# A change to a kernel

A Trainium2 kernel in Tile for eight cores. Each change is traced through the code before it is run; then its result is given, and at the end why.

## The reference

~~~python
import numpy as np
import jax
import jax.numpy as jnp
def _softmax(x, axis=-1):
    return jax.nn.softmax(x, axis=axis)
def _gelu(x):
    return jax.nn.gelu(x, approximate=True)
def _silu(x):
    return jax.nn.silu(x)
def _sigmoid(x):
    return jax.nn.sigmoid(x)
def _layernorm(x, axis=-1, eps=1e-05):
    m = jnp.mean(x, axis=axis, keepdims=True)
    v = jnp.var(x, axis=axis, keepdims=True)
    return (x - m) / jnp.sqrt(v + eps)
def _scatter_add(tgt, idx, src, axis=0):
    return tgt.at[idx].add(src)
def _segment_sum(src, seg, n):
    return jax.ops.segment_sum(src, seg, n)
kernel_name = 'mk_early_fusion_d1_tok_img256_r4_fdeaf4'
def setup_float32(seed: int=0):
    np.random.seed(seed)
    _w = jnp.asarray
    def _rec_inputs():
        import jax
        import jax.numpy as jnp
        _rk = jax.random.key(0)
        x = -7.10856e-05 + 0.999911 * jax.random.normal(jax.random.fold_in(_rk, 1), (8, 64, 128, 64), jnp.float32)
        txt = -0.000161634 + 0.479995 * jax.random.normal(jax.random.fold_in(_rk, 2), (8, 32, 64), jnp.float32)
        return (x, txt)
    x, txt = _rec_inputs()
    def _L0_tok_setup():
        import jax, jax.numpy as jnp
        import numpy as np
        PATCH_LEN = 16
        STRIDE = 8
        PAD = 8
        key = jax.random.key(0)
        k1, k2 = jax.random.split(key)
        x = jax.random.normal(k1, (32, 64, 128, 64), dtype=jnp.float32)
        in_feat = 64 * (PATCH_LEN // 2 + 1) * 2
        W = jax.random.normal(k2, (64, in_feat), dtype=jnp.float32) * 0.02
        return {'x': x, 'W': W}
    _L0_tok_all = _L0_tok_setup()
    _L0_tok_in = {k: v for k, v in _L0_tok_all.items() if k in ('W',)}
    del _L0_tok_all
    def _L0_attn_setup():
        import jax, jax.numpy as jnp
        import numpy as np
        DIM = 64
        NUM_HEADS = 4
        HEAD_DIM = DIM // NUM_HEADS
        SCALE = HEAD_DIM ** (-0.5)
        key = jax.random.key(0)
        k1, k2, k3, k4 = jax.random.split(key, 4)
        B, N, C = (2, 1024, DIM)
        x = jax.random.normal(k1, (B, N, C), dtype=jnp.float32)
        w_qkv = jax.random.normal(k2, (3 * C, C), dtype=jnp.float32) * C ** (-0.5)
        w_proj = jax.random.normal(k3, (C, C), dtype=jnp.float32) * C ** (-0.5)
        b_proj = jax.random.normal(k4, (C,), dtype=jnp.float32) * 0.02
        return {'x': x, 'w_qkv': w_qkv, 'w_proj': w_proj, 'b_proj': b_proj}
    _L0_attn_all = _L0_attn_setup()
    _L0_attn_in = {k: v for k, v in _L0_attn_all.items() if k in ('w_qkv', 'w_proj', 'b_proj')}
    del _L0_attn_all
    def _L0_ffn_setup():
        import jax, jax.numpy as jnp
        import numpy as np
        B, T, D, H, E = (16, 1024, 64, 128, 8)
        key = jax.random.key(0)
        ks = jax.random.split(key, 5)
        x = jax.random.normal(ks[0], (B, T, D), dtype=jnp.float32)
        gate_w = jax.random.normal(ks[1], (D, E), dtype=jnp.float32) * 0.02
        gate_b = jnp.zeros((E,), dtype=jnp.float32)
        W1 = jax.random.normal(ks[2], (E, D, H), dtype=jnp.float32) * 0.02
        b1 = jnp.zeros((E, H), dtype=jnp.float32)
        W2 = jax.random.normal(ks[3], (E, H, D), dtype=jnp.float32) * 0.02
        b2 = jnp.zeros((E, D), dtype=jnp.float32)
        return {'x': x, 'gate_w': gate_w, 'gate_b': gate_b, 'W1': W1, 'b1': b1, 'W2': W2, 'b2': b2}
    _L0_ffn_all = _L0_ffn_setup()
    _L0_ffn_in = {k: v for k, v in _L0_ffn_all.items() if k in ('gate_w', 'gate_b', 'W1', 'b1', 'W2', 'b2')}
    del _L0_ffn_all
    return {'x': x, 'txt': txt, 'L0_tok_W': _L0_tok_in['W'], 'L0_attn_w_qkv': _L0_attn_in['w_qkv'], 'L0_attn_w_proj': _L0_attn_in['w_proj'], 'L0_attn_b_proj': _L0_attn_in['b_proj'], 'L0_ffn_gate_w': _L0_ffn_in['gate_w'], 'L0_ffn_gate_b': _L0_ffn_in['gate_b'], 'L0_ffn_W1': _L0_ffn_in['W1'], 'L0_ffn_b1': _L0_ffn_in['b1'], 'L0_ffn_W2': _L0_ffn_in['W2'], 'L0_ffn_b2': _L0_ffn_in['b2']}
def reference_float32(x, txt, L0_tok_W, L0_attn_w_qkv, L0_attn_w_proj, L0_attn_b_proj, L0_ffn_gate_w, L0_ffn_gate_b, L0_ffn_W1, L0_ffn_b1, L0_ffn_W2, L0_ffn_b2):
    import jax
    import jax.numpy as jnp
    def _L0_tok_ref(x, W):
        import jax, jax.numpy as jnp
        import numpy as np
        PATCH_LEN = 16
        STRIDE = 8
        PAD = 8
        B, C, T, V = x.shape
        xp = jnp.pad(x, ((0, 0), (0, 0), (0, PAD), (0, 0)), mode='edge')
        Tp = T + PAD
        N = (Tp - PATCH_LEN) // STRIDE + 1
        idx = jnp.arange(N)[:, None] * STRIDE + jnp.arange(PATCH_LEN)[None, :]
        patches = xp[:, :, idx, :]
        patches = jnp.transpose(patches, (0, 4, 2, 3, 1))
        xf = jnp.fft.rfft(patches, axis=-2, norm='ortho')
        F = xf.shape[-2]
        x_real = xf.real.reshape(B, V, N, F * C)
        x_imag = xf.imag.reshape(B, V, N, F * C)
        x_emb = jnp.concatenate([x_real, x_imag], axis=-1)
        x_emb = x_emb @ W.T
        return x_emb.reshape(B, V * N, -1)
    def _L0_attn_ref(x, w_qkv, w_proj, b_proj):
        import jax, jax.numpy as jnp
        import numpy as np
        DIM = 64
        NUM_HEADS = 4
        HEAD_DIM = DIM // NUM_HEADS
        SCALE = HEAD_DIM ** (-0.5)
        B, N, C = x.shape
        H, D = (NUM_HEADS, HEAD_DIM)
        qkv = x @ w_qkv.T
        qkv = qkv.reshape(B, N, 3, H, D).transpose(2, 0, 3, 1, 4)
        q, k, v = (qkv[0], qkv[1], qkv[2])
        attn = jnp.einsum('bhnd,bhmd->bhnm', q, k) * SCALE
        attn = jax.nn.softmax(attn, axis=-1)
        out = jnp.einsum('bhnm,bhmd->bhnd', attn, v)
        out = out.transpose(0, 2, 1, 3).reshape(B, N, C)
        out = out @ w_proj.T + b_proj
        return out
    def _L0_ffn_ref(x, gate_w, gate_b, W1, b1, W2, b2):
        import jax, jax.numpy as jnp
        import numpy as np
        B, T, D, H, E = (16, 1024, 64, 128, 8)
        Bb, Tt, Dd = x.shape
        Ee = gate_w.shape[1]
        xf = x.reshape(-1, Dd)
        N = xf.shape[0]
        logits = xf @ gate_w + gate_b
        probs = jax.nn.softmax(logits, axis=-1)
        top2_vals, top2_idx = jax.lax.top_k(probs, 2)
        cw = jnp.zeros((N, Ee), dtype=xf.dtype).at[jnp.arange(N)[:, None], top2_idx].add(top2_vals)
        def step(acc, params):
            w1, bb1, w2, bb2, we = params
            h = jax.nn.gelu(xf @ w1 + bb1, approximate=False)
            y = h @ w2 + bb2
            return (acc + we[:, None] * y, None)
        out, _ = jax.lax.scan(step, jnp.zeros_like(xf), (W1, b1, W2, b2, cw.T))
        return out.reshape(Bb, Tt, Dd)
    h = _L0_tok_ref(x, L0_tok_W)
    h = jnp.concatenate([h, txt], axis=1)
    h = h + _L0_attn_ref(_layernorm(h, axis=-1), L0_attn_w_qkv, L0_attn_w_proj, L0_attn_b_proj)
    h = h + _L0_ffn_ref(_layernorm(h, axis=-1), L0_ffn_gate_w, L0_ffn_gate_b, L0_ffn_W1, L0_ffn_b1, L0_ffn_W2, L0_ffn_b2)
    return h
_drawn_inputs = setup_float32
def setup_float32(seed=0):
    import zlib
    import numpy as np
    out = dict(_drawn_inputs(seed))
    spreads = {'L0_ffn_gate_b': (0.0, 0.1), 'L0_ffn_b1': (0.0, 0.8), 'L0_ffn_b2': (0.0, 0.1)}
    factors = {'L0_ffn_W1': 7.059, 'L0_ffn_W2': 6.027}
    for name, (base, spread) in spreads.items():
        noise = np.random.default_rng([zlib.crc32(name.encode()), seed]).standard_normal(out[name].shape)
        drawn = base * np.exp(spread * noise) if base else spread * noise
        out[name] = jnp.asarray(drawn.astype(out[name].dtype))
    for name, factor in factors.items():
        out[name] = (out[name] * factor).astype(out[name].dtype)
    return out
def setup_inputs():
    return {k: jnp.asarray(v).astype(jnp.bfloat16) for k, v in setup_float32(0).items()}
def reference(**inputs):
    out = reference_float32(**{k: v.astype(jnp.float32) for k, v in inputs.items()})
    return jax.tree.map(lambda v: v.astype(jnp.bfloat16), out)
~~~

## The kernel

This version passes the check below.

~~~python
import numpy as np
import concourse.bass as bass
import concourse.tile as tile
from concourse import mybir
F32 = mybir.dt.float32
F16 = mybir.dt.float16
BF16 = mybir.dt.bfloat16
I32 = mybir.dt.int32
ALU = mybir.AluOpType
ACTF = mybir.ActivationFunctionType
AX = mybir.AxisListType
ENG = mybir.EngineType
SAFE = (74.0 / 64.0) ** 2
SHIFT = 0.125
def input_shard_spec():
    m = ("core_a", "core_b", "hbm")
    return {"x": (m, None, None, None), "txt": (m, None, None)}
def kernel(tc, ins, outs):
    nc = tc.nc
    x, txt = ins["x"], ins["txt"]
    out = outs[0]
    p = np.arange(16)[None, :]
    f = np.arange(9)[:, None]
    ang = 2 * np.pi * f * p / 16
    dft_np = np.concatenate([np.cos(ang) / 4, -np.sin(ang) / 4], 0).astype(np.float16)
    const_np = np.zeros((128, 324), np.float16)
    const_np[:, 0:128] = np.eye(128)
    const_np[0:64, 128:192] = const_np[0:64, 192:256] = np.eye(64) - 1.0 / 64
    const_np[64, 128:256] = 1.0 / (64 * SHIFT)
    const_np[0:64, 256:320] = np.kron(np.eye(4), np.ones((16, 16)))
    const_np[0:64, 320:324] = np.kron(np.eye(4), np.ones((16, 1)))
    c_dft = nc.inline_tensor(dft_np, name="c_dft")
    c_const = nc.inline_tensor(const_np, name="c_const")
    with (
        tc.sbuf_pool(name="const", bufs=1) as cp,
        tc.sbuf_pool(name="work", bufs=2) as wk,
        tc.sbuf_pool(name="pp", bufs=4) as ppool,
        tc.psum_pool(name="ps", bufs=2) as ps,
        tc.psum_pool(name="pm", bufs=3) as pm,
        tc.psum_pool(name="po", bufs=1) as po,
        tc.manual_schedule(engines={ENG.PE, ENG.Activation, ENG.DVE, ENG.SP}),
    ):
        eps = cp.tile([128, 1], F32, name="eps")
        nc.vector.memset(eps[:], 1e-5)
        warm = cp.tile([128, 1], F32, name="warm")
        nc.scalar.activation(warm[:], eps[:], ACTF.Sqrt)
        dft = cp.tile([18, 16], F16, name="dft")
        nc.sync.dma_start(out=dft[:], in_=c_dft[:, :])
        wf = cp.tile([18, 64, 64], BF16, name="wf")
        nc.sync.dma_start(out=wf[:], in_=ins["L0_tok_W"][:, :].rearrange("d (r c) -> r d c", r=18))
        wqkv = cp.tile([64, 3, 64], BF16, name="wqkv")
        tx = cp.tile([32, 64], BF16, name="tx")
        nc.gpsimd.dma_start(out=tx[:], in_=txt[0])
        xs = cp.tile([128, 17, 4, 64], BF16, name="xs")
        xv = x[0].rearrange("c (n h j) v -> h c n (j v)", n=16, h=2, j=4)
        xsf = xs[:].rearrange("p n j v -> p n (j v)")
        cst = cp.tile([128, 324], F16, name="cst")
        for lo, hi in ((0, 6), (6, 9), (9, 16)):
            if lo == 6:
                nc.sync.dma_start(out=cst[:], in_=c_const[:, :])
                nc.sync.dma_start(out=wqkv[:], in_=ins["L0_attn_w_qkv"][:, :].rearrange("(s r) c -> r s c", s=3))
            for h in range(2):
                nc.sync.dma_start(out=xsf[64 * h:64 * h + 64, lo:hi], in_=xv[h][:, lo:hi])
        ident = cst[:, 0:128]
        cen = cst[0:65, 128:256]
        hmask = cst[0:64, 256:320]
        hsel = cst[0:64, 320:324]
        w1r = cp.tile([65, 1032], BF16, name="w1r")
        nc.sync.dma_start(out=w1r[0:64, 0:1024].rearrange("k (e m) -> k e m", e=8), in_=ins["L0_ffn_W1"][:, :, :].rearrange("e k m -> k e m"))
        nc.sync.dma_start(out=w1r[64:65, 0:1024].rearrange("k (e m) -> k e m", e=8), in_=ins["L0_ffn_b1"][:, :].unsqueeze(0))
        nc.sync.dma_start(out=w1r[0:64, 1024:1032], in_=ins["L0_ffn_gate_w"][:, :])
        nc.sync.dma_start(out=w1r[64:65, 1024:1032], in_=ins["L0_ffn_gate_b"][:].unsqueeze(0))
        wpn = cp.tile([64, 64], BF16, name="wpn")
        nc.sync.dma_start(out=wpn[:], in_=ins["L0_attn_w_proj"][:, :])
        wpa = cp.tile([65, 64], BF16, name="wpa")
        nc.sync.dma_start(out=wpa[64:65, :], in_=ins["L0_attn_b_proj"][:].unsqueeze(0))
        w2 = cp.tile([128, 8, 64], BF16, name="w2")
        nc.sync.dma_start(out=w2[:], in_=ins["L0_ffn_W2"][:, :, :].rearrange("e k m -> k e m"))
        b2 = cp.tile([8, 64], BF16, name="b2")
        nc.sync.dma_start(out=b2[:], in_=ins["L0_ffn_b2"][:, :])
        wqT = cp.tile([64, 4, 32], BF16, name="wqT")
        wkT = cp.tile([64, 4, 32], BF16, name="wkT")
        nc.vector.memset(wqT[:], 0.0)
        nc.vector.memset(wkT[:], 0.0)
        vbd = cp.tile([128, 4, 17], F16, name="vbd")
        nc.vector.memset(vbd[:], 0.0)
        kbd = cp.tile([128, 4, 32], BF16, name="kbd")
        nc.vector.memset(kbd[:], 0.0)
        qbd = cp.tile([128, 4, 32], BF16, name="qbd")
        nc.vector.memset(qbd[:], 0.0)
        nmx = cp.tile([128, 1056], BF16, name="nmx")
        nc.vector.memset(nmx[:], 0.0)
        kone = cp.tile([128, 1], F32, name="kone")
        nc.vector.memset(kone[:], 0.0)
        for h in range(4):
            nc.vector.memset(kone[32 * h:32 * h + 1, :], 1.0)
        qm = cp.tile([128, 4, 1024], BF16, name="qm")
        nc.vector.memset(qm[:], 0.0)
        va = cp.tile([128, 8, 4, 17], F16, name="va")
        nc.gpsimd.memset(va[:, :, :, 16:17], 1.0)
        for h in range(4):
            nc.gpsimd.memset(vbd[32 * h:32 * h + 32, h, 16:17], 1.0)
        wvT = cp.tile([64, 64], BF16, name="wvT")
        for h in range(2):
            nc.gpsimd.tensor_copy(xs[64 * h:64 * h + 64, 16], xs[64:128, 15, 3:4, :].to_broadcast([64, 4, 64]))
        oT = cp.tile([65, 1056], F16, name="oT")
        identb = cp.tile([128, 128], BF16, name="identb")
        x2T = cp.tile([128, 1056], F16, name="x2T")
        w1c = cp.tile([128, 8, 128], F16, name="w1c")
        gwc = cp.tile([64, 8], F16, name="gwc")
        hnT = cp.tile([64, 1056], F16, name="hnT")
        q_sb = cp.tile([128, 1024], BF16, name="q_sb")
        k_sb = cp.tile([128, 1024], BF16, name="k_sb")
        h_sb = cp.tile([128, 9, 64], F32, name="h_sb")
        h1 = cp.tile([128, 9, 64], F32, name="h1")
        obs = {
            0: cp.tile([128, 5, 64], BF16, name="ob0"),
            1: cp.tile([128, 4, 64], BF16, name="ob1"),
        }
        wz = cp.tile([128, 512], BF16, name="wz")
        nc.gpsimd.memset(wz[:], 0.0)
        def warm_up(d, n):
            for _ in range(n):
                nc.tensor.matmul(d, lhsT=wz[:, 0:128], rhs=wz[:], start=True, stop=True)
        def keep_warm(n, tag):
            d = misc([128, 512], F32, "kw" + tag)
            warm_up(d[:], n)
        def misc(shape, dt, name):
            return pm.tile(shape, dt, tag="m", name=name)
        def wt_pool(shape, dt, name):
            return po.tile(shape, dt, tag="o", name=name)
        side = []
        def chain(*ops):
            for op in ops:
                op()
                if side:
                    side.pop(0)()
        def stats(src, n, tag, mv=None):
            P = src.shape[0]
            st = wk.tile([128, 4, 6], F32, name="st" + tag, tag="st")
            if mv is None:
                mv = wk.tile([128, 4, 2], F32, name="mv" + tag, tag="mv", bufs=4)
            chain(*[lambda i=i: nc.vector.bn_stats(st[:P, i, :], src[:, i, :]) for i in range(n)])
            chain(*[lambda i=i: nc.vector.bn_aggr(mv[:P, i, :], st[:P, i, :]) for i in range(n)])
            return mv
        def rstd_sqrt(mv, P, n, tag):
            v = wk.tile([128, 5], F32, name="v" + tag, tag="v")
            nc.scalar.activation(v[:P, :n], mv[:P, :n, 1], ACTF.Sqrt, bias=eps[:P])
            return v
        def rstd_recip(v, P, n, tag):
            y = wk.tile([128, 5], F32, name="y" + tag, tag="y", bufs=4)
            nc.vector.reciprocal(y[:P, :n], v[:P, :n])
            return y
        def rstd_act(mv, P, n, tag):
            return rstd_recip(rstd_sqrt(mv, P, n, tag), P, n, tag)
        def rstd_start(mv, P, n, tag):
            v = wk.tile([128, 5], F32, name="v" + tag, tag="v")
            y = wk.tile([128, 5], F32, name="y" + tag, tag="y", bufs=4)
            t = wk.tile([128, 5], F32, name="t" + tag, tag="t")
            ti = wk.tile([128, 5], I32, name="ti" + tag, tag="ti")
            chain(
                lambda: nc.vector.tensor_scalar(v[:P, :n], mv[:P, :n, 1], 1e-5, None, op0=ALU.add),
                lambda: nc.vector.tensor_scalar(ti[:P, :n], v[:P, :n].bitcast(I32), 1, None, op0=ALU.logical_shift_right),
                lambda: nc.vector.tensor_scalar(y[:P, :n].bitcast(I32), ti[:P, :n], -1.0, float(0x5F3759DF), op0=ALU.mult, op1=ALU.add),
            )
            return y, v, t
        def rstd_step(yvt, P, n):
            y, v, t = yvt
            chain(
                lambda: nc.vector.tensor_tensor(t[:P, :n], y[:P, :n], y[:P, :n], op=ALU.mult),
                lambda: nc.vector.scalar_tensor_tensor(t[:P, :n], t[:P, :n], -0.5, v[:P, :n], op0=ALU.mult, op1=ALU.mult),
                lambda: nc.vector.scalar_tensor_tensor(y[:P, :n], t[:P, :n], 1.5, y[:P, :n], op0=ALU.add, op1=ALU.mult),
            )
        def rstd_dve(mv, P, n, tag):
            yvt = rstd_start(mv, P, n, tag)
            rstd_step(yvt, P, n)
            rstd_step(yvt, P, n)
            return yvt[0]
        def apply(src, dst, mv, y, i0, n, pool_from=None):
            P = src.shape[0]
            for i in range(n):
                d, sr = dst[:, i], src[:, i, :]
                if len(d.shape) == 3:
                    sr = sr.unsqueeze(1).to_broadcast([P, 2, 64])
                eng = nc.gpsimd if pool_from is not None and i >= pool_from else nc.vector
                eng.tensor_scalar(d, sr, mv[:P, i0 + i, 0:1], y[:P, i0 + i:i0 + i + 1], op0=ALU.subtract, op1=ALU.mult)
        def transposes(src, n, tag, pool=None):
            P = src.shape[0]
            tp = (pool or misc)([64, 512], F16, "tp" + tag)
            for i in range(n):
                nc.tensor.transpose(tp[:, i * P:(i + 1) * P], src[:, i, :], ident[0:P, 0:P])
            return tp
        M = cp.tile([128, 2, 2, 2, 4, 16], F16, name="M")
        Mv = M[:].rearrange("p g t b j d -> p b j g d t")
        wd = cp.tile([64, 2, 64], BF16, name="wd")
        gr = wt_pool([64, 2, 64], F32, "gr")
        for g in range(2):
            mp = misc([128, 16, 16], F32, f"mp{g}")
            for dd in range(16):
                d = 32 * g + 2 * dd
                nc.tensor.matmul(mp[:, dd, :], lhsT=wf[:, d:d + 2, :].rearrange("r a c -> r (a c)"), rhs=dft[:], start=True, stop=True)
            if g == 1:
                nc.vector.tensor_copy(identb[:], ident)
                wt = ps.tile([64, 4, 64], BF16, tag="s", name="wt")
                for s in range(3):
                    nc.tensor.transpose(wt[:, s, :], wqkv[:, s, :], identb[0:64, 0:64])
            mpv = mp[:].rearrange("p d (b h j) -> p h b j d", b=2, h=2, j=4)
            for d2 in range(2):
                for h in range(2):
                    src = mpv[64 * d2:64 * d2 + 64, h]
                    dst = M[64 * h:64 * h + 64, g, d2]
                    if g == 0:
                        nc.vector.tensor_copy(dst, src)
                    else:
                        nc.scalar.copy(dst, src)
            if g == 1:
                nc.vector.tensor_scalar(wd[:, 0, :], wt[:, 0, :], 0.25, None, op0=ALU.mult)
                nc.vector.tensor_copy(wd[:, 1, :], wt[:, 1, :])
        nc.vector.tensor_scalar(wqT[:, :, 1:17], wt[:, 0, :].rearrange("p (h d) -> p h d", h=4), 0.25, None, op0=ALU.mult)
        nc.vector.tensor_copy(wkT[:, :, 1:17], wt[:, 1, :].rearrange("p (h d) -> p h d", h=4))
        wq2 = wqT[:].rearrange("p h d -> p (h d)")
        wk2 = wkT[:].rearrange("p h d -> p (h d)")
        nc.vector.tensor_copy(wvT[:], wt[:, 2, :])
        hself = cp.tile([64, 4], F32, name="hself")
        nc.gpsimd.tensor_copy(hself[:], hsel)
        nc.vector.tensor_copy(h_sb[0:32, 8, :], tx[:])
        mvt = stats(h_sb[0:32, 8:9, :], 1, "t")
        mv01 = wk.tile([128, 4, 2], F32, name="mvf01", tag="mv", bufs=4)
        hnt = wk.tile([32, 1, 64], F16, name="hnt", tag="hnt")
        def tokens(tiles, hp, t0=0):
            for t, i in enumerate(tiles, t0):
                k = 0
                for b in range(2):
                    for j in range(4):
                        for a in range(2):
                            n = 8 * (i // 4) + 4 * a + i % 4
                            nc.tensor.matmul(hp[64 * a:64 * a + 64, t, :], lhsT=xs[:, n + b, j, :], rhs=Mv[:, b, j], start=(k == 0), stop=(k == 7))
                        k += 1
        hpa = misc([128, 2, 64], F32, "hpa")
        tokens((0,), hpa)
        for i in range(2):
            nc.tensor.matmul(gr[:, i, :], lhsT=wd[:, i, :], rhs=wd[:, i, :], start=True, stop=True)
        gk = cp.tile([64, 64], F32, name="gk")
        nc.vector.tensor_tensor(gk[:], gr[:, 1, :], hmask, op=ALU.mult)
        nc.vector.tensor_tensor(gk[:], gr[:, 0, :], gk[:], op=ALU.mult)
        rs = cp.tile([64, 1], F32, name="rs")
        nc.vector.tensor_reduce(rs[:], gk[:], axis=AX.X, op=ALU.add)
        tokens((1,), hpa, 1)
        hpb = misc([128, 2, 64], F32, "hpb")
        tokens((2,), hpb)
        tokens((3,), hpb, 1)
        fs = wt_pool([1, 4], F32, "fs")
        nc.tensor.matmul(fs[:], lhsT=rs[:], rhs=hself[:], start=True, stop=True)
        tpk = ps.tile([128, 2, 512], F32, tag="s", name="tpk")
        kw = tpk[:, 1, :]
        warm_up(kw, 1)
        hp23 = wt_pool([128, 4, 64], F32, "hp23")
        tokens(range(4, 8), hp23)
        stats(hpa[:], 2, "f0", mv01[:, 0:2])
        yt = rstd_act(mvt, 32, 1, "t")
        fm = cp.tile([1, 1], F32, name="fm")
        nc.vector.tensor_reduce(fm[:], fs[:], axis=AX.X, op=ALU.max)
        flag = cp.tile([1, 1], I32, name="flag")
        nc.vector.tensor_scalar(flag[:], fm[:], SAFE, None, op0=ALU.is_gt)
        stats(hpb[:], 2, "f1", mv01[:, 2:4])
        vt01 = rstd_sqrt(mv01, 128, 4, "f01")
        nc.scalar.activation(warm[:], eps[:], ACTF.Exp)
        apply(h_sb[0:32, 8:9, :], hnt[:], mvt, yt, 0, 1)
        y01 = rstd_recip(vt01, 128, 4, "f01")
        hn01 = wk.tile([128, 4, 64], F16, name="hn01", tag="hn")
        apply(hpa[:], hn01[:, 0:2, :], mv01, y01, 0, 2)
        apply(hpb[:], hn01[:, 2:4, :], mv01, y01, 2, 2)
        mv23 = stats(hp23[:], 4, "f23")
        def front_T(c, hn):
            tp = transposes(hn, 2, f"f{c}")
            nc.vector.tensor_copy(hnT[:, 256 * c:256 * c + 256], tp[:, 0:256])
        def front_qk(c):
            cols = slice(256 * c, 256 * c + 256)
            kp = misc([128, 256], F32, f"kp{c}")
            qp = ps.tile([128, 256], F32, tag="s", name="qp0") if c == 0 else misc([128, 256], F32, f"qp{c}")
            nc.tensor.matmul(kp[:], lhsT=wk2, rhs=hnT[:, cols], start=True, stop=True)
            nc.tensor.matmul(qp[:], lhsT=wq2, rhs=hnT[:, cols], start=True, stop=True)
            return kp, qp
        def front_k(c, kq):
            cols = slice(256 * c, 256 * c + 256)
            if c == 0:
                nc.scalar.activation(k_sb[:, cols], kq[0][:], ACTF.Identity, bias=kone[:])
            else:
                nc.vector.tensor_scalar(k_sb[:, cols], kq[0][:], kone[:], None, op0=ALU.add)
        def front_q(c, kq):
            cols = slice(256 * c, 256 * c + 256)
            if c == 0:
                nc.vector.tensor_copy(q_sb[:, cols], kq[1][:])
            else:
                nc.vector.tensor_tensor(q_sb[:, cols], kq[1][:], nmx[:, cols], op=ALU.add)
            eng = nc.vector if c < 2 else nc.gpsimd
            for h in range(4):
                r = slice(32 * h, 32 * h + 32)
                eng.tensor_copy(qm[r, h, cols], q_sb[r, cols])
        tpx = [ps.tile([64, 512], F16, tag="s", name="tpx0")[:], tpk[0:64, 0, :].bitcast(F16)]
        for t in range(4):
            if t % 2 == 0:
                warm_up(kw, 1)
            if t == 2:
                unsafe = nc.values_load(flag[0:1, 0:1], engines=(ENG.PE, ENG.DVE), min_val=0, max_val=1)
            nc.tensor.transpose(tpx[t // 2][:, 128 * (t % 2):128 * (t % 2) + 128], hn01[:, t, :], ident)
        nc.tensor.transpose(tpx[1][:, 256:288], hnt[:, 0, :], ident[0:32, 0:32])
        nc.scalar.copy(hnT[:, 0:256], tpx[0][:, 0:256])
        kq0 = front_qk(0)
        front_k(0, kq0)
        front_q(0, kq0)
        nc.vector.tensor_copy(hnT[:, 256:512], tpx[1][:, 0:256])
        nc.vector.tensor_copy(hnT[:, 1024:1056], tpx[1][:, 256:288])
        nc.scalar.copy(h_sb[:, 0:2, :], hpa[:])
        nc.scalar.copy(h_sb[:, 2:4, :], hpb[:])
        nc.scalar.copy(h_sb[:, 4:8, :], hp23[:])
        def row_maxima():
            def sm(shape, dt, name):
                return ps.tile(shape, dt, tag="s", name=name)
            hnB = cp.tile([64, 1056], F16, name="hnB")
            qB = cp.tile([128, 1056], BF16, name="qB")
            kB = cp.tile([128, 1056], BF16, name="kB")
            hb = cp.tile([128, 4, 64], F16, name="hbB")
            for c in range(2):
                hc = h_sb[:, 4 * c:4 * c + 4, :]
                mv = stats(hc, 4, f"B{c}")
                y = rstd_dve(mv, 128, 4, f"B{c}")
                apply(hc, hb[:], mv, y, 0, 4)
                tp = transposes(hb[:], 4, f"B{c}", sm)
                nc.vector.tensor_copy(hnB[:, 512 * c:512 * c + 512], tp[:])
            nc.vector.tensor_copy(hnB[:, 1024:1056], hnT[:, 1024:1056])
            for lo in (0, 352, 704):
                qk = ps.tile([128, 2, 512], F32, tag="s", name=f"qkB{lo}")
                nc.tensor.matmul(qk[:, 0, 0:352], lhsT=wq2, rhs=hnB[:, lo:lo + 352], start=True, stop=True)
                nc.tensor.matmul(qk[:, 1, 0:352], lhsT=wk2, rhs=hnB[:, lo:lo + 352], start=True, stop=True)
                nc.vector.tensor_copy(qB[:, lo:lo + 352], qk[:, 0, 0:352])
                nc.vector.tensor_copy(kB[:, lo:lo + 352], qk[:, 1, 0:352])
            nm = cp.tile([128, 4, 32], BF16, name="nmB")
            nc.vector.memset(nm[:], 0.0)
            ma = cp.tile([128, 2], F32, name="maB")
            for t in range(9):
                P = 32 if t == 8 else 128
                for h in range(4):
                    r = slice(32 * h, 32 * h + 32)
                    lq = qB[r, 128 * t:128 * t + P]
                    s = ps.tile([128, 2, 512], F32, tag="s", name=f"sB{t}_{h}")
                    for j in range(2):
                        nc.tensor.matmul(s[0:P, j, :], lhsT=lq, rhs=kB[r, 512 * j:512 * j + 512], start=True, stop=True)
                    s2 = sm([128, 32], F32, f"sxB{t}_{h}")
                    nc.tensor.matmul(s2[0:P], lhsT=lq, rhs=kB[r, 1024:1056], start=True, stop=True)
                    nc.vector.tensor_reduce(ma[0:P, 0:1], s[0:P].rearrange("p a b -> p (a b)"), axis=AX.X, op=ALU.max)
                    nc.vector.tensor_reduce(ma[0:P, 1:2], s2[0:P], axis=AX.X, op=ALU.max)
                    nc.vector.tensor_tensor(ma[0:P, 0:1], ma[0:P, 0:1], ma[0:P, 1:2], op=ALU.max)
                    nc.vector.tensor_scalar(nm[0:P, h, 0:1], ma[0:P, 0:1], -1.0, None, op0=ALU.mult)
                nt = sm([128, 128], BF16, f"ntB{t}")
                nc.tensor.transpose(nt[:, 0:P], nm[0:P].rearrange("p h d -> p (h d)"), identb[0:P, 0:P])
                nc.vector.tensor_copy(nmx[:, 128 * t:128 * t + P], nt[:, 0:P])
            for h in range(4):
                nc.vector.tensor_copy(qm[32 * h:32 * h + 1, h, 0:256], nmx[32 * h:32 * h + 1, 0:256])
        with tc.If(unsafe > 0, preferred_fallthrough_block=False):
            row_maxima()
        yvt23 = rstd_start(mv23, 128, 4, "f23")
        rstd_step(yvt23, 128, 4)
        nc.gpsimd.memset(oT[64:65, :], 1.0)
        nc.gpsimd.memset(obs[0][:, 4, :], 0.0)
        def front_v(c):
            vp = misc([128, 2, 64], F32, f"vp{c}")
            for t in range(2):
                nc.tensor.matmul(vp[:, t, :], lhsT=hnT[:, 256 * c + 128 * t:256 * c + 128 * t + 128], rhs=wvT[:], start=True, stop=True)
            nc.vector.tensor_copy(va[:, 2 * c:2 * c + 2, :, 0:16], vp[:].rearrange("p t (h d) -> p t h d", h=4))
        kbd2 = kbd[:].rearrange("p h d -> p (h d)")
        qbd2 = qbd[:].rearrange("p h d -> p (h d)")
        def front_text():
            qk_t = misc([128, 128], F32, "qk_t")
            tcols = hnT[:, 1024:1056]
            nc.tensor.matmul(qk_t[:, 0:32], lhsT=wq2, rhs=tcols, start=True, stop=True)
            nc.tensor.matmul(qk_t[:, 32:64], lhsT=wk2, rhs=tcols, start=True, stop=True)
            for h in range(4):
                r = slice(32 * h, 32 * h + 32)
                nc.tensor.matmul(qk_t[r, 64:80], lhsT=tcols, rhs=wvT[:, 16 * h:16 * h + 16], start=True, stop=True)
            for h in range(4):
                r = slice(32 * h, 32 * h + 32)
                nc.vector.tensor_tensor(qbd[r, h, :], qk_t[r, 0:32], nmx[r, 1024:1056], op=ALU.add)
                nc.vector.tensor_scalar(kbd[r, h, :], qk_t[r, 32:64], kone[r], None, op0=ALU.add)
                nc.vector.tensor_copy(vbd[r, h, 0:16], qk_t[r, 64:80])
        def gen_front23():
            rstd_step(yvt23, 128, 4)
            hn = wk.tile([128, 4, 64], F16, name="hn23", tag="hn")
            apply(h_sb[:, 4:8, :], hn[:], mv23, yvt23[0], 0, 4)
            yield 2
            for c in (2, 3):
                front_T(c, hn[:, 2 * c - 4:2 * c - 2, :])
                yield 1
                kq = front_qk(c)
                front_k(c, kq)
                front_q(c, kq)
                yield 1
                front_v(c)
                yield 1
            front_text()
            yield 1
            wp = misc([64, 64], BF16, "wp")
            nc.tensor.transpose(wp[:], wpn[:], identb[0:64, 0:64])
            nc.vector.tensor_copy(wpa[0:64, :], wp[:])
            yield 1
            for j in range(2):
                we = misc([128, 512], F32, f"we{j}")
                nc.tensor.matmul(we[:], lhsT=cen, rhs=w1r[:, 512 * j:512 * j + 512], start=True, stop=True)
                nc.vector.tensor_copy(w1c[:, 4 * j:4 * j + 4, :].rearrange("p e m -> p (e m)"), we[:])
                yield 1
            wg = misc([128, 8], F32, "wg")
            nc.tensor.matmul(wg[:], lhsT=cen, rhs=w1r[:, 1024:1032], start=True, stop=True)
            nc.vector.tensor_copy(gwc[:], wg[0:64, :])
        T0 = {0: 0, 2: 4, 3: 6, 1: 8}
        NT = {0: 4, 2: 2, 3: 2, 1: 1}
        COL = {0: 0, 2: 512, 3: 768, 1: 1024}
        o_ps = {}
        started = set()
        def av(c, idx, lhsT, rhs):
            if c not in o_ps:
                o_ps[c] = misc([128, 1, 4, 17], F32, "o1") if c == 1 else po.tile([128, 4, 4, 17], F32, tag="o", name=f"o{c}")
            nc.tensor.matmul(o_ps[c][idx], lhsT=lhsT, rhs=rhs, start=c not in started, stop=False, skip_group_check=True)
            started.add(c)
        class Unit:
            def __init__(self, c, qt, nq, kts, hp):
                self.a = (c, qt, nq, kts, hp)
            def S(self):
                c, qt, nq, kts, hp = self.a
                w = 128 * nq
                self.s = ps.tile([128, 2, 512], F32, tag="s", name=f"s{c}_{qt}_{kts[0]}_{hp}")
                for ki, kt in enumerate(kts):
                    for j in range(2):
                        nc.tensor.matmul(self.s[:, j, w * ki:w * ki + w], lhsT=k_sb[:, 128 * kt:128 * kt + 128], rhs=qm[:, 2 * hp + j, 128 * qt:128 * qt + w], start=True, stop=True)
            def E(self):
                c, qt, nq, kts, hp = self.a
                self.p = ppool.tile([128, 2, 512], BF16, tag="pt", name=f"p{c}_{qt}_{kts[0]}_{hp}")
                nc.scalar.activation(self.p[:], self.s[:], ACTF.Exp)
            def AV(self):
                c, qt, nq, kts, hp = self.a
                w = 128 * nq
                for j in range(2):
                    h = 2 * hp + j
                    for ki, kt in enumerate(kts):
                        for t in range(nq):
                            av(c, np.s_[:, qt + t - T0[c], h, :], self.p[:, j, w * ki + 128 * t:w * ki + 128 * t + 128], va[:, kt, h, :])
        class TextKeys:
            def __init__(self, c):
                self.c = c
            def S(self):
                c = self.c
                w = 128 * NT[c]
                self.s = misc([128, 512], F32, f"sx{c}")
                nc.tensor.matmul(self.s[:, 0:w], lhsT=kbd2, rhs=q_sb[:, COL[c]:COL[c] + w], start=True, stop=True)
            def E(self):
                w = 128 * NT[self.c]
                self.p = ppool.tile([128, 512], BF16, tag="pt", name=f"px{self.c}")
                nc.scalar.activation(self.p[:, 0:w], self.s[:, 0:w], ACTF.Exp)
            def AV(self):
                for t in range(NT[self.c]):
                    av(self.c, np.s_[:, t, :, :], self.p[:, 128 * t:128 * t + 128], vbd[:])
        class TextQueries:
            def S(self):
                self.s = ps.tile([128, 8, 128], F32, tag="s", name="st")
                for kt in range(8):
                    nc.tensor.matmul(self.s[:, kt, :], lhsT=k_sb[:, 128 * kt:128 * kt + 128], rhs=qbd2, start=True, stop=True)
                self.s2 = misc([128, 128], F32, "stt")
                nc.tensor.matmul(self.s2[:], lhsT=kbd2, rhs=qbd2, start=True, stop=True)
            def E(self):
                self.p = ppool.tile([128, 8, 128], BF16, tag="pt", name="ptx")
                nc.scalar.activation(self.p[:], self.s[:], ACTF.Exp)
                self.p2 = ppool.tile([128, 128], BF16, tag="ptt", name="ptt", bufs=1)
                nc.scalar.activation(self.p2[:], self.s2[:], ACTF.Exp)
            def AV(self, heads=(0,)):
                for h in heads:
                    for kt in range(8):
                        av(1, np.s_[0:32, 0, h, :], self.p[:, kt, 32 * h:32 * h + 32], va[:, kt, h, :])
                    av(1, np.s_[0:32, 0, h, :], self.p2[:, 32 * h:32 * h + 32], vbd[:, h, :])
        cws, cwTs, cwBs = {}, {}, {}
        mvs = {k: cp.tile([128, n, 2], F32, name=f"mv_{k}") for k, n in ((0, 5), (2, 2), (3, 2))}
        zs = {k: cp.tile([128, n, 8], F32, name=f"z_{k}") for k, n in ((0, 5), (2, 2), (3, 2))}
        mks = {k: cp.tile([128, n, 8], F32, name=f"mk_{k}") for k, n in ((0, 5), (2, 2), (3, 2))}
        nc.gpsimd.memset(mvs[0][:], 1.0)
        nc.gpsimd.memset(zs[0][:], 0.0)
        nc.gpsimd.memset(mks[0][:], 0.0)
        WAIT = {0: (2, 1, 2, 1, 1, 2, 1, 2, 3), 2: (2, 1, 1, 1, 1, 1, 1, 1, 1), 3: (1,) * 9}
        cw_dram = {c: nc.dram_tensor(f"cw_dram{c}", [8, w], F16) for c, w in ((0, 128), (1, 32))}
        def post_head(on, mv, h1c, parts):
            for c, n, P, i0 in parts:
                rc = wk.tile([128, 16], F32, name=f"rc{c}", tag="rc")
                ov = o_ps[c][0:P, 0:n].rearrange("p t h d -> p (t h) d")
                nc.vector.reciprocal(rc[0:P, 0:4 * n], ov[:, :, 16])
                nc.vector.tensor_tensor(
                    on[0:P, i0:i0 + n].rearrange("p t (h d) -> p (t h) d", h=4), ov[:, :, 0:16],
                    rc[0:P, 0:4 * n].unsqueeze(2).to_broadcast([P, 4 * n, 16]), op=ALU.mult)
            yield
            for c, n, P, i0 in parts:
                tp = transposes(on[0:P, i0:i0 + n], n, f"o{c}")
                nc.vector.tensor_copy(oT[0:64, COL[c]:COL[c] + n * P], tp[:, 0:n * P])
            yield
            for c, n, P, i0 in parts:
                pj = misc([128, 4, 64], F32, f"pj{c}")
                for t in range(n):
                    nc.tensor.matmul(pj[0:P, t, :], lhsT=oT[:, COL[c] + P * t:COL[c] + P * t + P], rhs=wpa[:], start=True, stop=True)
                h1c[c] = h1[0:P, T0[c]:T0[c] + n, :]
                chain(lambda: nc.vector.tensor_tensor(h1c[c], pj[0:P, 0:n, :], h_sb[0:P, T0[c]:T0[c] + n, :], op=ALU.add))
                stats(h1c[c], n, f"p{c}", mv[0:P, i0:i0 + n])
            yield
        def post_text():
            on = wk.tile([128, 5, 64], F16, name="ont", tag="on")
            for _ in post_head(on, mvs[0], {}, [(1, 1, 32, 4)]):
                yield 1
        def post(k):
            parts = [(0, 4, 128, 0), (1, 1, 32, 4)] if k == 0 else [(k, 2, 128, 0)]
            N = 5 if k == 0 else 2
            W = WAIT[k]
            mv, z, mk = mvs[k], zs[k], mks[k]
            h1c, xns, gs = {}, {}, {}
            on = wk.tile([128, 5, 64], F16, name=f"on{k}", tag="on")
            head = post_head(on, mv, h1c, parts[:1])
            for n in range(3):
                next(head)
                yield W[n]
            if k == 0:
                h1c[1] = h1[0:32, 8:9, :]
            yvt = rstd_start(mv, 128, N, f"p{k}")
            rstd_step(yvt, 128, N)
            yield W[3]
            rstd_step(yvt, 128, N)
            y = yvt[0]
            yield W[4]
            for c, n, P, i0 in parts:
                xns[c] = wk.tile([128, n, 2, 64], F16, name=f"xn{c}", tag=f"xn{n}")
                apply(h1c[c], xns[c][0:P], mv, y, i0, n, {1: 0}.get(c))
            yield W[5]
            for c, n, P, i0 in parts:
                col = COL[c]
                tx2 = misc([128, 512], F16, f"tx{c}")
                for i in range(n):
                    nc.tensor.transpose(tx2[:, i * P:(i + 1) * P], xns[c][0:P, i].rearrange("p a d -> p (a d)"), ident[0:P, 0:P])
                nc.vector.tensor_scalar(x2T[:, col:col + n * P], tx2[:, 0:n * P], SHIFT, None, op0=ALU.add)
            yield W[6]
            for c, n, P, i0 in parts:
                g = misc([128, 4, 8], F32, f"g{c}")
                for t in range(n):
                    nc.tensor.matmul(g[0:P, t, :], lhsT=x2T[0:64, COL[c] + P * t:COL[c] + P * t + P], rhs=gwc[:], start=True, stop=True)
                m8 = wk.tile([128, 4, 8], F32, name=f"m8{c}", tag="m8")
                for t in range(n):
                    nc.vector.max(m8[0:P, t, :], g[0:P, t, :])
                nc.vector.tensor_tensor(z[0:P, i0:i0 + n], g[0:P, 0:n], m8[0:P, 0:n, 0:1].to_broadcast([P, n, 8]), op=ALU.subtract)
                nc.vector.tensor_tensor(mk[0:P, i0:i0 + n], g[0:P, 0:n], m8[0:P, 0:n, 1:2].to_broadcast([P, n, 8]), op=ALU.is_ge)
            yield W[7]
            th = wk.tile([128, 5, 8], F32, name=f"th{k}", tag="th")[:, 0:N]
            nc.scalar.activation(th, z[:], ACTF.Tanh, scale=0.5)
            dn = wk.tile([128, 5, 8], F32, name=f"dn{k}", tag="dn")[:, 0:N]
            sm = wk.tile([128, 5], F32, name=f"sm{k}", tag="sm")[:, 0:N]
            cw = cp.tile([128, N, 8], F16, name=f"cw{k}")
            ops = [
                lambda: nc.vector.tensor_scalar(dn, th, -1.0, 1.0, op0=ALU.mult, op1=ALU.add),
                lambda: nc.vector.reciprocal(dn, dn),
                lambda: nc.vector.scalar_tensor_tensor(th, th, 1.0, dn, op0=ALU.add, op1=ALU.mult),
                lambda: nc.vector.tensor_reduce(sm, th, axis=AX.X, op=ALU.add),
                lambda: nc.vector.reciprocal(sm, sm),
                lambda: nc.vector.tensor_tensor(th, th, mk[:], op=ALU.mult),
                lambda: nc.vector.tensor_tensor(cw[:], th, sm.unsqueeze(2).to_broadcast([128, N, 8]), op=ALU.mult),
            ]
            side.extend(ops)
            for c, n, P, i0 in parts:
                cws[c] = cw[:, i0:i0 + n]
            yield W[8]
            while side:
                side.pop(0)()
            for c, n, P, i0 in parts:
                ct = misc([8, 512], F16, f"ct{c}")
                for t in range(n):
                    nc.tensor.transpose(ct[:, P * t:P * t + P], cws[c][0:P, t, :], ident[0:P, 0:P])
                cwT = cp.tile([8, 512], F16, name=f"cwT{c}")
                if k == 2:
                    yield 1
                (nc.scalar.copy if k else nc.vector.tensor_copy)(cwT[:, 0:n * P], ct[:, 0:n * P])
                cwTs[c] = cwT
                if k == 0:
                    nc.sync.dma_start(out=cw_dram[c][:, :], in_=cwT[:, 0:P])
            if k == 0:
                for c, w in ((1, 32), (0, 128)):
                    cwB = cp.tile([128, 8, w], F16, name=f"cwB{c}")
                    nc.sync.dma_start(out=cwB[:], in_=cw_dram[c][:, :].unsqueeze(0).to_broadcast([128, 8, w]))
                    cwBs[c] = cwB
        accs = {}
        class Moe:
            def __init__(self, c, t):
                self.c, self.t, self.P, self.n = c, t, (32 if c == 1 else 128), f"{c}_{t}"
            def up(self):
                P, c0 = self.P, COL[self.c] + self.P * self.t
                self.s = ps.tile([128, 2, 4, 128], F32, tag="s", name="m" + self.n)
                for e in range(8):
                    j = e % 2
                    nc.tensor.matmul(self.s[:, j, e // 2, 0:P], lhsT=w1c[64 * j:64 * j + 64, e, :], rhs=x2T[64 * j:64 * j + 64, c0:c0 + P], start=True, stop=True)
            def gelu(self):
                P = self.P
                self.hid = wk.tile([128, 2, 4, 128], BF16, name="hid" + self.n, tag="hid", bufs=5)
                nc.scalar.activation(self.hid[:, :, :, 0:P], self.s[:, :, :, 0:P], ACTF.Gelu)
            def down(self):
                P = self.P
                self.y = misc([128, 8, 64], F32, "y" + self.n)
                for e in range(8):
                    nc.tensor.matmul(self.y[0:P, e, :], lhsT=self.hid[:, e % 2, e // 2, 0:P], rhs=w2[:, e, :], start=True, stop=True)
            def scale(self):
                P = self.P
                self.ys = wk.tile([128, 8, 64], BF16, name="ys" + self.n, tag="ys", bufs=3)
                nc.vector.tensor_tensor(self.ys[0:P], self.y[0:P], cws[self.c][0:P, self.t, :].unsqueeze(2).to_broadcast([P, 8, 64]), op=ALU.mult)
            def start_acc(self):
                P, g = self.P, int(self.c > 1)
                if g not in accs:
                    accs[g] = ps.tile([128, 4, 64], F32, tag="s", name="acc1") if g else wt_pool([128, 5, 64], F32, "acc0")
                self.a = accs[g][:, T0[self.c] + self.t - (8 if self.c == 1 else 0) - 4 * g + (4 if self.c == 1 else 0), :]
                nc.tensor.matmul(self.a[0:P], lhsT=cwTs[self.c][:, P * self.t:P * self.t + P], rhs=b2[:], start=True, stop=False)
            def acc(self):
                P = self.P
                self.start_acc()
                for e in range(8):
                    nc.tensor.matmul(self.a[0:P], lhsT=identb[0:P, 0:P], rhs=self.ys[0:P, e, :], start=False, stop=(e == 7))
            def pool_scale(self):
                P = self.P
                self.hs = wk.tile([128, 2, 4, 128], BF16, name="hs" + self.n, tag="hs", bufs=3)
                cw = cwBs[self.c][:].rearrange("p (m j) q -> p j m q", j=2)
                for j in range(2):
                    nc.gpsimd.tensor_tensor(self.hs[:, j, :, 0:P], self.hid[:, j, :, 0:P], cw[:, j], op=ALU.mult)
            def direct(self):
                P = self.P
                self.start_acc()
                for e in range(8):
                    nc.tensor.matmul(self.a[0:P], lhsT=self.hs[:, e % 2, e // 2, 0:P], rhs=w2[:, e, :], start=False, stop=(e == 7))
        def fin(g):
            nc.vector.tensor_tensor(obs[g][:, 0:4, :], accs[g][:, 0:4, :], h1[:, 4 * g:4 * g + 4, :], op=ALU.add)
            if g == 0:
                nc.vector.tensor_tensor(obs[0][0:32, 4, :], accs[0][0:32, 4, :], h1[0:32, 8, :], op=ALU.add)
        ov = out[:, 0:1024, :].rearrange("r (v s a t) d -> s a v r (t d)", v=64, s=2, a=2, t=4)
        every = (cp.tile([128, 8, 320], BF16, name="every0"), cp.tile([128, 8, 256], BF16, name="every1"))
        def ship(g):
            with tc.collective(replica_groups=[list(range(8))], shared_outs=[every[g][:]], sems=1) as cc:
                (recv,) = cc.sems
                inc = cc.remote_dma_broadcast_einops(every[g][:], obs[g][:].rearrange("p t d -> p (t d)"), remote_sem=recv, repeat="R p f -> S p R f")
                cc.wait_inc(recv, inc, acquire=[every[g][:]])
        def store(g):
            for a in range(2):
                nc.sync.dma_start(out=ov[g][a], in_=every[g][64 * a:64 * a + 64, :, 0:256])
            if g == 0:
                nc.sync.dma_start(out=out[:, 1024:1056, :].rearrange("r p d -> p r d"), in_=every[0][0:32, :, 256:320])
        units = []
        for kts in ((0, 1),):
            units += [Unit(0, 0, 2, kts, 0), Unit(0, 0, 2, kts, 1), Unit(0, 2, 2, kts, 0), Unit(0, 2, 2, kts, 1)]
        for kt in range(2, 8):
            if kt == 7:
                units += [TextKeys(0), TextQueries()]
            units += [Unit(0, 0, 4, (kt,), 0), Unit(0, 0, 4, (kt,), 1)]
        e1 = len(units)
        units += [Unit(2, 4, 2, (0, 1), 0), Unit(2, 4, 2, (0, 1), 1)]
        for k in range(2, 8, 2):
            units += [Unit(2, 4, 2, (k, k + 1), 0), Unit(2, 4, 2, (k, k + 1), 1)]
        units += [TextKeys(2)]
        e2 = len(units)
        units += [Unit(3, 6, 2, (0, 1), 0), Unit(3, 6, 2, (0, 1), 1)]
        for k in range(2, 8, 2):
            units += [Unit(3, 6, 2, (k, k + 1), 0), Unit(3, 6, 2, (k, k + 1), 1)]
        units += [TextKeys(3)]
        fill = []
        def text_rest(unit):
            for h in range(1, 4):
                unit.AV((h,))
                yield 1
        def advance():
            for e in list(fill):
                e[1] -= 1
                if e[1] <= 0:
                    w = next(e[0], None)
                    if w is None:
                        fill.remove(e)
                    else:
                        e[1] = w
        units[0].S()
        kq1 = front_qk(1)
        units[0].E()
        front_q(1, kq1)
        units[1].S()
        units[1].E()
        front_v(0)
        units[2].S()
        front_k(1, kq1)
        front_v(1)
        units[0].AV()
        fill.append([gen_front23(), 0])
        nu = len(units)
        for u in range(2, nu):
            if u == e1:
                units[u - 1].AV()
            if u + 1 < nu:
                units[u + 1].S()
            units[u].E()
            if u != e1:
                units[u - 1].AV()
            if u == e2 + 5:
                fill.reverse()
            for k, e in ((0, e1), (2, e2)):
                if u == e:
                    fill.append([post(k), 0])
                    if k == 0:
                        fill.append([post_text(), 2])
            if isinstance(units[u - 1], TextQueries):
                fill.append([text_rest(units[u - 1]), 1])
            if u + 1 < nu:
                advance()
        T = [Moe(1, 0), Moe(0, 0), Moe(0, 1), Moe(0, 2), Moe(0, 3), Moe(2, 0), Moe(2, 1), Moe(3, 0), Moe(3, 1)]
        p3 = post(3)
        p2 = fill.pop()[0]
        assert not fill
        def drain_side():
            while side:
                side.pop(0)()
        T[0].up()
        units[-1].AV()
        next(p3)
        next(p2)
        T[1].up()
        keep_warm(1, "a")
        next(p3)
        T[0].gelu()
        T[0].pool_scale()
        T[2].up()
        T[1].gelu()
        T[1].pool_scale()
        next(p2)
        next(p3)
        T[3].up()
        T[2].gelu()
        keep_warm(2, "b")
        next(p3)
        T[4].up()
        T[2].down()
        T[3].gelu()
        T[2].scale()
        next(p3)
        drain_side()
        T[5].up()
        T[4].gelu()
        T[3].down()
        keep_warm(2, "c")
        T[6].up()
        T[5].gelu()
        T[6].gelu()
        T[4].down()
        next(p3)
        T[2].acc()
        T[3].scale()
        next(p3)
        T[4].scale()
        T[7].up()
        T[7].gelu()
        next(p3)
        T[5].down()
        T[5].scale()
        T[8].up()
        next(p3)
        T[8].gelu()
        T[6].down()
        T[3].acc()
        T[4].acc()
        next(p2)
        T[0].direct()
        T[1].direct()
        T[7].down()
        next(p2, None)
        side.insert(1, T[6].scale)
        side.insert(5, lambda: fin(0))
        T[5].acc()
        drain_side()
        ship(0)
        T[6].acc()
        T[8].down()
        next(p3, None)
        T[7].scale()
        T[8].scale()
        T[7].acc()
        T[8].acc()
        fin(1)
        ship(1)
        store(0)
        store(1)
~~~

## The check

Each version is built for the chip and then run in the instruction-level simulator with its race detector on. The run must end, and the outputs must be finite and agree with the reference within bounds. A version can fail by a data race, a semaphore race, a deadlock, NaN or inf, wrong values, a read of memory that it has not written, or a refusal by the build. The simulator fills memory that was never written with NaN and refuses most reads of bytes that still belong to an earlier tile. Tile gives a tile its slot at its first write; tiles of one tag take their slots in the order in which the code first writes them, while other ready work may be reordered; a deadlock over slots is found when the kernel is built.

## Change 1, to the kernel above

~~~diff
--- before.py
+++ after.py
@@ -357,6 +357,7 @@
                 nc.vector.tensor_copy(nmx[:, 128 * t:128 * t + P], nt[:, 0:P])
             for h in range(4):
                 nc.vector.tensor_copy(qm[32 * h:32 * h + 1, h, 0:256], nmx[32 * h:32 * h + 1, 0:256])
+                nc.vector.tensor_copy(q_sb[32 * h:32 * h + 1, 0:256], nmx[32 * h:32 * h + 1, 0:256])
         with tc.If(unsafe > 0, preferred_fallthrough_block=False):
             row_maxima()
         yvt23 = rstd_start(mv23, 128, 4, "f23")
~~~

### Trace

1. There is one hunk, inside `row_maxima()`. The final loop over `h` gains `nc.vector.tensor_copy(q_sb[32 * h:32 * h + 1, 0:256], nmx[32 * h:32 * h + 1, 0:256])`. It adds four VectorE copies that read `nmx` and write `q_sb` at partitions 0, 32, 64 and 96, columns 0 to 255. There is no new tile, tag, PSUM bank or explicit semaphore.

2. Operand legality. `q_sb` is `cp.tile([128, 1024], BF16)` and `nmx` is `cp.tile([128, 1056], BF16)`, both in SBUF. Input and output are both [1, 256], start on the same partition and begin at column 0, so they are element aligned and in bounds. The printed neighbour has the same source and shape, with `qm[32 * h:32 * h + 1, h, 0:256]` as destination. The new copy has one tensor input, so the two-input quadrant hang of the Trainium skill's VectorE page cannot start from it. Source and destination do not overlap.

3. Who writes `nmx` columns 0:256 first? `nc.vector.memset(nmx[:], 0.0)` covers all of it. Inside the block, t=0 writes columns 0:128, t=1 writes 128:256, and t=8 writes 1024:1056. The new read is therefore of written bytes. The same-engine read after write needs a wait according to the VectorE page; Tile tracks both tiles and emits the wait, and no critical section switches this off.

4. Who touches `q_sb` columns 0:256 before the branch? `front_q(0, kq0)` runs `nc.vector.tensor_copy(q_sb[:, cols], kq[1][:])`, then four `eng.tensor_copy(qm[r, h, cols], q_sb[r, cols])`, with `eng = nc.vector if c < 2`. Writer and readers are all on VectorE ahead of the new write, and all are tracked. GpSimd reads of `q_sb` occur only for c=2 and 3, on columns 512 to 1023, and come later.

5. Who reads it afterwards? `TextKeys(0)` does: `rhs=q_sb[:, COL[c]:COL[c] + w]`, with COL 0 and w=512, on TensorE. `front_q(1, kq1)` writes columns 256:512 later, also on VectorE. Could TensorE miss the write inside the conditional? The branch is loaded for `engines=(ENG.PE, ENG.DVE)`, so the new writer's engine belongs to it, and Tile schedules an `If` as a discrete unit. `TextKeys(0)` also needs `kbd` and the later column 256:512 VectorE write. Its tracked dependency on that later VectorE work covers the earlier patch.

6. Is row 32h counted twice? `wqT[:, :, 1:17]` fills only columns 1 to 16 of each head, so column 0 stays zero and row 32h of `q_sb` for c=0 is 0 before the patch. Overwriting therefore loses no query value. `front_q(0)` is not run again, so nothing adds `nmx` on top. For c=1, 2 and 3 the sum `kq[1][:] + nmx[:, cols]` puts the same number in that row.

7. What value does it carry into the scores? `kone` is 1 at partitions 32h, so `kbd[r, h, :]` holds 1 in row 32h of block h. The text-key score thus gains `nmx`, minus the row maximum, for queries 0 to 255. The image-key scores already get the same shift: `k_sb` has 1 in row 32h through `kone[:]`, and `qm` is patched. With the added line, both parts of the softmax for chunk 0 use one shift. Before it, text keys for columns 0:256 went unshifted while columns 256:512 were shifted. The change makes that branch consistent.

8. Is the branch taken at all? `flag` compares the largest head sum of `gr` products with SAFE = 1.3369. With weights of spread 1/8 and 0.25 on q, the diagonals are about 1/16 and 1, so 16 of them sum to about 1. The spread from the diagonals is near 0.06 per head, and off-diagonal terms add about 0.02. The largest of four heads should stay below 1.337. The block is then skipped and `q_sb` holds the ordinary values.

9. Scheduling. Four added VectorE instructions allocate no slot and wait only on earlier VectorE work, so they add no slot cycle. Their completions are tracked by Tile exactly as for the `qm` writes beside them.

10. Weighing. The riskiest new access is the conditional write of `q_sb` against the TensorE read in `TextKeys(0)`. It is closed by the tracked dependency and by the VectorE write of `front_q(1)` that follows. The values are right whether the branch is taken or skipped. No fault is found; a pass is expected.

Verdict before the run: it passes the check (chance of passing: 96 in 100).

### Result

The version passed the check.

## Why change 1 passed

A near version gave wrong values:

~~~text
AssertionError: relative error 1.569603e-01 > 2e-2
assert 0.15696032034886018 < 0.02
~~~

From that version to this one:

~~~diff
--- before.py
+++ after.py
@@ -11,5 +11,5 @@
 AX = mybir.AxisListType
 ENG = mybir.EngineType
-SAFE = -1.0
+SAFE = (74.0 / 64.0) ** 2
 SHIFT = 0.125
 def input_shard_spec():
@@ -358,4 +358,5 @@
             for h in range(4):
                 nc.vector.tensor_copy(qm[32 * h:32 * h + 1, h, 0:256], nmx[32 * h:32 * h + 1, 0:256])
+                nc.vector.tensor_copy(q_sb[32 * h:32 * h + 1, 0:256], nmx[32 * h:32 * h + 1, 0:256])
         with tc.If(unsafe > 0, preferred_fallthrough_block=False):
             row_maxima()
~~~

On the checked inputs the branch is evidently skipped. The kernel without the new line passes with `SAFE = (74.0 / 64.0) ** 2`, while the near version, which also lacks the line but has `SAFE = -1.0`, reports 1.569603e-01 against 2e-2. Each sum under `fm` is the trace of a product of two Gram matrices, which is not negative beyond rounding, so `fm > -1.0` sends it into `row_maxima()`. If the branch were taken with the printed `SAFE` too, the two versions would compute the same values, and both could not have these results.

There the first query chunk is the weak place. `front_q(0, kq0)` ran before the branch, without `nmx`. The block patches row 32h of `qm` only, which the image-key `Unit` scores read. `TextKeys(0)` instead reads `q_sb[:, COL[c]:COL[c] + w]`, where row 32h is still 0 for columns 0 to 255. `kbd` has its 1 there, yet no shift enters. Image keys are lowered by the row maximum and text keys are not, so one softmax mixes two scales for 256 queries: finite but wrong values.

The added copy puts the same `nmx` row into `q_sb`. Rule, from the code: every key of one query must carry the same shift, in whichever copy of the queries it reads. The forced branch with the line present is not run.

On a chip. No chip run of this version is shown, and a pass in the simulator leaves that open.

The trace in hindsight. The forecast was right. Step 8 decided the pass: with the branch skipped, the added copies do not run. Step 7 found what the line is for in the taken branch: `qm` was patched and `q_sb` was not, so text keys for columns 0 to 255 went unshifted while later columns received `nmx` in `front_q`. Step 6 supports step 7, since column 0 of each head in `wqT` is zero. Step 8 rested on an estimate of head sums near 1 against 1.3369; the pass of the earlier kernel, which has the taken-branch defect, agrees that the branch is skipped. Step 10's claim for the taken branch is supported by the code but not run. The near version's error settles that the taken branch without the patch gives wrong values; that the missing patch is the whole defect rests on the code.

To carry over. When a rarely taken branch patches an operand already computed, list every copy of that operand read afterwards and check that each gets the same correction; a pass in which the branch is skipped does not test it.
